# A change to a kernel

A Trainium2 kernel in raw Bass. Each change is traced through the code before it is run; then its result is given, and at the end why.

## The inputs

The reference program's inputs, by name, type and shape:

~~~text
x: float32 [12500, 256]
src: int32 [212500]
dst: int32 [212500]
edge_type_8: int32 [212500]
edge_weight: float32 [212500]
L0_gnn_weight: float32 [8, 8192]
L0_ffn_attention_mask: float32 [8, 1, 1, 512]
L0_ffn_wr: float32 [256, 1]
L0_ffn_br: float32 [1]
L0_ffn_w1: float32 [256, 1024]
L0_ffn_b1: float32 [1024]
L0_ffn_w2: float32 [1024, 256]
L0_ffn_b2: float32 [256]
L1_gnn_W: float32 [256, 256]
L1_gnn_att_src: float32 [4, 64]
L1_gnn_att_dst: float32 [4, 64]
L1_gnn_bias: float32 [256]
L1_ffn_Wg: float32 [256, 8]
L1_ffn_bg: float32 [8]
L1_ffn_W1: float32 [8, 256, 512]
L1_ffn_b1: float32 [8, 512]
L1_ffn_W2: float32 [8, 512, 256]
L1_ffn_b2: float32 [8, 256]
~~~

## The kernel

This version passes the check below. Parts that the changes do not touch are left out, as marked.

~~~python
from contextlib import ExitStack
import concourse.bass as bass
from concourse import mybir
F32 = mybir.dt.float32
I32 = mybir.dt.int32
ALU = mybir.AluOpType
ACT = mybir.ActivationFunctionType
AX = mybir.AxisListType
ds = bass.ds
P = 128
N = 12500
E = 212500
D = 256
HALVES = D // P
# ... lines 15 to 19 left out
HEADS, CH = 4, 64
# ... lines 21 to 27 stand in the diff
WIDE = SPAN * P
# ... lines 29 to 38 left out
AHEAD = 8
# ... lines 40 to 55 stand in the diff
BATCH = 32
# ... lines 57 to 63 stand in the diff
    for i in range(peel):
# ... lines 65 to 71 left out
def wait_past(eng, semaphore, n):
    if not isinstance(n, int) or n > 0:
        eng.wait_ge(semaphore, n)
def gnn_kernel(nc, a, out):
    ctx = ExitStack()
    def dram(name, shape, dt=F32):
        return nc.dram_tensor(name, shape, dt, kind="Internal").ap()
# ... lines 79 to 86 stand in the diff
    with ctx:
        in_use = []
        def sem(name):
            in_use.append(nc.alloc_semaphore(name=name))
            return in_use[-1]
# ... lines 92 to 95 left out
        def at(stack, name, shape, dt=F32):
            return stack.enter_context(nc.sbuf_tensor(name, shape, dt))
# ... lines 98 to 106 left out
        window = at(ctx, "window", [P, P])
# ... lines 108 to 113 left out
        with nc.Block() as block:
            @block.gpsimd
            def _(pool):
# ... lines 117 to 121 left out
                pool.affine_select(out=ident[:, :], in_=ident[:, :], compare_op=ALU.not_equal, fill=1.0,
                                   base=0, pattern=[[-1, P]], channel_multiplier=1).then_inc(made, 1)
            @block.vector
            def _(v):
                v.memset(ones[:, :], 1.0).then_inc(made_v, 1)
                v.wait_ge(made, 5)
                v.tensor_copy(window[:, :], iota_i[:, :]).then_inc(made_v, 1)
# ... lines 129 to 132 left out
        sums = at(sums_of, "sums", [P, HALVES, NR + P])
        gather_of = ExitStack()
        first = at(gather_of, "s2_first", [1, CHUNKS // 2 + 1], I32)
        index = at(gather_of, "s2_index", [P, CHUNKS], I32)
        local = at(gather_of, "s2_local", [P, CHUNKS + AHEAD])
        weight = at(gather_of, "s2_weight", [P, CHUNKS + AHEAD])
        with ExitStack() as st:
# ... lines 140 to 149 left out
            hT = at(st, "s1_hT", [P, 2, HALVES, P])
# ... lines 151 to 158 stand in the diff
            turned, hT_ready = sem("s1_turned"), sem("s1_hT_ready")
# ... lines 160 to 164 left out
            with nc.Block() as block:
                @block.sync
                def _(sp):
                    sp.dma_start(rel_w[:, :, :], a["rel_w"]).then_inc(w_in, 16)
                    def load(t, i, b):
                        sp.dma_start(xt[:, b, :], x_tiles[ds(t * P, P), :]).then_inc(x_in[b], 16)
                    load(0, 0, 0)
                    load(1, 0, 1)
                    sp.dma_start(index[:, :], a["type_chunk"]).then_inc(edges_in, 16)
                    sp.dma_start(source, a["src_chunk"]).then_inc(edges_in, 16)
                    sp.dma_start(ends, a["dst_chunk"]).then_inc(edges_in, 16)
                    sp.dma_start(chunk_first, a["dst_chunk"][0:1, :].broadcast_to([P, CHUNKS])).then_inc(edges_in, 16)
# ... lines 177 to 179 left out
                    with sp.Fori(0, PAIRS - 1) as i:
                        for b in range(2):
# ... lines 182 to 194 stand in the diff
                        pool.wait_ge(moments, t + 1)
# ... lines 196 to 202 stand in the diff
                    def norm(t, i, b):
# ... lines 204 to 209 left out
                        v.tensor_scalar(h[:, b, :], xt[:, b, :], mv[:, b, 0:1], rstd[:, b, :],
                                        ALU.subtract, ALU.mult).then_inc(normed, 1)
# ... lines 212 to 219 left out
                    def local_ends():
                        v.tensor_tensor(local[:, 0:CHUNKS], ends, chunk_first, ALU.subtract).then_inc(edges_done, 1)
# ... lines 222 to 227 left out
                    def step(t, i, b, left):
                        if left:
# ... lines 230 to 232 left out
                        if left == 1:
                            gather_index()
                            odd_up()
# ... lines 236 to 246 stand in the diff
                    def copy_hT(t, b):
                        act.wait_ge(turned, t + 1)
                        act.activation(hT[:, b, :, :], psT[b][:, :, :], ACT.Copy).then_inc(hT_ready, 1)
                    def step(t, i, b, left):
                        if left:
# ... lines 252 to 258 left out
                        act.dma_start(table_tiles[ds(t * P, P), :, :], rows[:, b, :, :]).then_inc(stored[b], 16)
                    copy_hT(0, 0)
                    by_tiles(act, step)
                    for b in range(2):
                        act.wait_ge(stored[b], 16 * PAIRS)
# ... lines 264 to 284 left out
        with ExitStack() as st:
# ... lines 286 to 289 left out
            cleared = sem("s2_cleared")
# ... lines 291 to 295 left out
            with nc.Block() as block:
# ... lines 297 to 309 left out
                def _(pool):
                    def gathers(i, g, first_pass):
# ... lines 312 to 314 left out
                        for s in range(g * GRP, (g + 1) * GRP):
                            pool.indirect_dma_start(
                                out=rows[:, s, :], out_offset=None, in_=rel_table[:, :],
                                in_offset=bass.IndirectOffsetOnAxis(ap=staged[:, 2 * s // SLOTS, s % (SLOTS // 2):s % (SLOTS // 2) + 1], axis=0),
# ... lines 319 to 378 left out
        with ExitStack() as st:
# ... lines 380 to 399 left out
            unturned, x1_done, stats_done, moments, guarded = sem("s3_unturned"), sem("s3_x1_done"), sem("s3_stats"), sem("s3_moments"), sem("s3_guarded")
# ... lines 401 to 607 left out
        b2 = at(ffn_of, "b2", [P, D])
# ... lines 609 to 612 left out
        with ExitStack() as st:
# ... lines 614 to 623 left out
            over = at(st, "s4_over", [P, NT])
            same = at(st, "s4_same", [P, NT])
            count = at(st, "s4_count", [P, DIGITS])
# ... lines 627 to 632 left out
            tile_i = at(st, "s4_tile_i", [P, 1], I32)
# ... lines 634 to 643 left out
            psC = bank(st, "s4_psC", DIGITS)
# ... lines 645 to 651 left out
            done, counted, total = sem("s4_done"), sem("s4_counted"), sem("s4_total")
            w_in, slots_made, marked, turned, prefixed, summed, hits, found, listed = (
# ... lines 654 to 658 left out
            with nc.Block() as block:
# ... lines 660 to 669 left out
                def _(pool):
                    pool.affine_select(out=upto[:, :], in_=ones[:, :], compare_op=ALU.is_ge, fill=0.0,
                                       base=0, pattern=[[1, P]], channel_multiplier=-1).then_inc(tri, 1)
                    pool.iota(digits_i[:, :], pattern=[[1, DIGITS]], base=1, channel_multiplier=0).then_inc(digits_made, 1)
                    pool.wait_ge(biased, 1)
                    pool.affine_select(out=logits[:, :], in_=logits[:, :], compare_op=ALU.is_ge, fill=-3.4e38,
                                       base=N - 1, pattern=[[-P, NT]], channel_multiplier=-1).then_inc(padded, 1)
# ... lines 677 to 994 left out
        sums = at(ctx, "sums8", [P, HALVES, NR + P])
# ... lines 996 to 1007 left out
        with ExitStack() as st:
# ... lines 1009 to 1038 left out
            psRC = st.enter_context(nc.psum_tensor("s8_psRC", [P, 512], F32))
# ... lines 1040 to 1082 left out
            rows_in, edges_made, edges_out = sem("s7_rows_in"), sem("s7_edges_made"), sem("s7_edges_out")
# ... lines 1084 to 1089 left out
            with nc.Block() as block:
# ... lines 1091 to 1143 left out
                def _(pool):
                    def gather(s, b):
                        pool.indirect_dma_start(out=rows[:, b * BATCH + s, :], out_offset=None, in_=xp_table[0:NR, :],
                                                in_offset=bass.IndirectOffsetOnAxis(ap=index[:, b, s:s + 1], axis=0)).then_inc(gathered[b], 16)
# ... lines 1148 to 1157 left out
                    for j in range(KR):
                        pool.indirect_dma_start(out=rows[:, BATCH + j, :], out_offset=None, in_=xp_table[0:NR, :],
                                                in_offset=bass.IndirectOffsetOnAxis(ap=tail_index[:, j:j + 1], axis=0)).then_inc(tail_in, 16)
# ... lines 1161 to 1298 left out
                def _(v):
# ... lines 1300 to 1457 left out
                    count = [0]
                    def then(ins):
                        count[0] += 1
                        ins.then_inc(step_done, 1)
                        v.wait_ge(step_done, count[0])
# ... lines 1463 to 1576 left out
        b2 = at(ctx, "exp_b2", [P, X, D])
        tile_row = at(ctx, "tile_row", [1, TILES], I32)
        tile_exp = at(ctx, "tile_exp", [1, TILES], I32)
        exp_in = sem("exp_in")
        with ExitStack() as st:
# ... lines 1582 to 1587 left out
            rstd = at(st, "s9_rstd", [P, 2, 2])
# ... lines 1589 to 1596 stand in the diff
            least_of = at(st, "s9_least_of", [P, 2, X, X])
            order = at(st, "s9_order", [P, 2, X, X])
# ... lines 1599 to 1614 stand in the diff
            def spare_columns(k, at_col, *shape):
                size = 1
                for n in shape:
                    size *= n
                view = sums[:, k, at_col:at_col + size]
                if len(shape) == 2:
                    return view.rearrange("p (a b) -> p a b", a=shape[0])
                return view.rearrange("p (a b c) -> p a b c", a=shape[0], b=shape[1])
# ... lines 1623 to 1635 stand in the diff
            psR = psGate[:, 0:4, :].rearrange("p (b j) x -> p b j x", b=2)
            psC = psGate[:, 4:12, :].rearrange("p (b j) x -> p b j x", b=2)
            psT = bank(st, "s11_psT", HALVES, P)
            psG = [bank(st, f"s11_psG{b}", H1 // P, P) for b in range(2)]
            psY = [bank(st, "s11_psY", D), psX[0][:, 0, :]]
            x_in, x3_out = [sem(f"s9_x_in{b}") for b in range(2)], [sem(f"s9_x3_out{b}") for b in range(3)]
# ... lines 1642 to 1652 stand in the diff
            tile_turned, tile_hT_ready, up_done, active, down_done, y_done = (sem(f"s11_{n}") for n in ("turned", "hT_ready", "up_done", "active", "down_done", "y_done"))
            def expert(eng, t):
                return eng.value_load(tile_exp[0:1, ds(t, 1)], min_val=0, max_val=X - 1)
            def tile_of(q):
                t = 2 * (q - OPEN)
                return t if t >= 0 else None
            def rest_of_tiles(eng, step):
                for t in range(SLOT_TILES, ALONE):
                    step(t, t // 2, t % 2, 2, t % RING, t // RING)
# ... lines 1662 to 1664 left out
                for s in range(RING):
                    step(TILES - RING + s, (TILES - RING + s) // 2, s % 2, min(2, RING - 1 - s), s, TILES // RING - 1)
            with nc.Block() as block:
                @block.sync
                def _(sp):
# ... lines 1670 to 1673 left out
                        sp.dma_start(out[2 * q * P:2 * (q + 1) * P, :].rearrange("(j p) d -> p j d", p=P), x3[:, q % 3, :, :]).then_inc(x3_out[q % 3], 16)
# ... lines 1675 to 1740 stand in the diff
                    pool.iota(limit_i[:, :], pattern=[[1, X]], base=3 - X, channel_multiplier=0).then_inc(const_i, 1)
                    def root(q):
                        pool.wait_ge(guarded, q + 1)
# ... lines 1744 to 1761 stand in the diff
                        add_to_out(t, t // 2, t % 2, 2, t % RING, t // RING)
# ... lines 1763 to 1780 stand in the diff
                @block.scalar
                def _(act):
                    def hold(q):
                        for k in range(HALVES):
                            act.activation(sums[:, k, 2 * q * P:2 * (q + 1) * P], sums[:, k, 2 * q * P:2 * (q + 1) * P], ACT.Identity,
                                           bias=bias[:, k:k + 1]).then_inc(held, 1)
                    def exp_below(q):
                        act.wait_ge(unturned, q + 1)
# ... lines 1789 to 1793 left out
                    def tokens(q):
                        if q >= MOVED:
                            act.wait_ge(scattered[q % MOVED], 64 * (q // MOVED))
                        act.activation(moved[:, q % MOVED, :, D].bitcast(I32), token_i[:, 2 * q:2 * q + 2], ACT.Copy).then_inc(tokens_in, 1)
# ... lines 1798 to 1806 left out
                    def gelu(t, b):
                        act.wait_ge(up_done, t + 1)
                        wait_past(act, down_done, t - 1)
                        for c in range(H1 // P):
                            g = act.activation(hid[:, b, c, :], psG[b][:, c, :], ACT.Gelu,
                                               bias=w1_now[:, b, HALVES * H1 + c:HALVES * H1 + c + 1])
                        g.then_inc(active, 1)
                    def step(t, i, b, left, s, r):
                        if left:
                            gelu(t + 1, 1 - b)
                        if left == 2:
# ... lines 1818 to 1820 left out
# ... lines 1821 to 1827 stand in the diff
                    act.wait_ge(made, 2 * MOVED)
                    for q in range(SLOTS9):
                        t = tile_of(q)
                        if t is not None:
                            gelu(t + 1, 1)
                            copy_tile_hT(t + 2, 0)
                        if q == OPEN - 1:
# ... lines 1835 to 1851 left out
                def _(pe):
# ... lines 1853 to 1904 left out
                    def down(t, b, k):
                        e = expert(pe, t)
                        pe.wait_ge(active, t + 1)
                        if isinstance(t, int) and t <= SLOT_TILES:
                            wait_past(pe, y_done, t)
                        else:
                            pe.wait_ge(y_done, t - 1)
                        pe.sem_inc(down_go, 1)
                        for c in range(H1 // P):
                            mm = pe.matmul(psY[k], hid[:, b, c, :], w2[:, ds(e, 1), c * D:(c + 1) * D].rearrange("p o n -> p (o n)"),
                                           start=(c == 0), stop=(c == H1 // P - 1))
                        mm.then_inc(down_done, 1)
                    def step(t, i, b, left, s, r, k=None):
                        if left:
                            up(t + 1, 1 - b)
                        if left == 2:
                            turn_tile(t + 2, (s + 2) % RING, r + s // 2)
# ... lines 1922 to 1928 stand in the diff
                            pe.wait_ge(exp_in, 16 * (2 * X + 1))
                            turn_tile(0, 0, 0)
                        if t is not None:
                            step(t, t // 2, 0, 2, t % RING, t // RING, 0)
                        if q < PAIRS:
                            turn(q)
                        if q + 2 < PAIRS:
# ... lines 1936 to 1948 left out
                def _(v):
# ... lines 1950 to 1973 left out
                    def normalise(q, j):
# ... lines 1975 to 1977 left out
                        v.tensor_scalar(moved[:, q % MOVED, j, 0:D], x3[:, q % 3, j, :], mv[:, q % 2, j, 0:1], rstd[:, q % 2, j:j + 1],
                                        ALU.subtract, ALU.mult).then_inc(normed, 1)
                    def score(q):
                        v.wait_ge(scored, q + 1)
                        if q > 1:
                            v.wait_ge(numbered, q - 1)
                        v.tensor_tensor(gate[:, q % 2, :, :], psR[:, q % 2, :, :], bg[:, :].unsqueeze(1).broadcast_to([P, 2, X]), ALU.add).then_inc(gated, 1)
# ... lines 1985 to 1989 left out
                    def earlier(q):
                        v.wait_ge(compared, q + 1)
                        v.tensor_tensor(least_of[:, :, :, :], least_of[:, :, :, :],
                                        lower[:, :, :].unsqueeze(1).broadcast_to([P, 2, X, X]), ALU.mult).then_inc(ordered, 1)
                    def against(q):
                        v.wait_ge(ordered, q + 1)
                        v.tensor_tensor(order[:, :, :, :], least_of[:, :, :, :],
                                        least_of[:, :, :, :].rearrange("p q i j -> p q j i"), ALU.subtract).then_inc(differed, 1)
                    def choose(q):
                        v.wait_ge(differed, q + 1)
                        v.tensor_reduce(rank[:, q % 2, :, :], order[:, :, :, :], AX.X, ALU.add).then_inc(ranked, 1)
                    def mark(q):
                        v.wait_ge(ranked, q + 1)
                        v.tensor_tensor(mask[:, q % 2, :, :], rank[:, q % 2, :, :], limit[:, :].unsqueeze(1).broadcast_to([P, 2, X]), ALU.is_lt).then_inc(masked, 1)
                    def count_first(q):
# ... lines 2005 to 2012 stand in the diff
                        v.tensor_tensor(place[:, q % 2, :, :], psC[:, q % 2, 0:2, :], counts[:, q % 2, :, :], ALU.add).then_inc(assigned, 1)
# ... lines 2014 to 2024 stand in the diff
                    def two_places(q):
                        v.wait_ge(chosen, q + 1)
                        v.tensor_reduce(both[:, q % 2, :], place[:, q % 2, :, :], AX.X, ALU.add).then_inc(summed, 1)
                        v.tensor_reduce(second[:, q % 2, :], place[:, q % 2, :, :], AX.X, ALU.max).then_inc(summed, 1)
                    def note(q):
                        v.wait_ge(summed, 2 * q + 2)
                        v.tensor_copy(slots[:, 2 * q:2 * q + 2, 1], second[:, q % 2, :]).then_inc(placed, 1)
                        v.tensor_tensor(slots[:, 2 * q:2 * q + 2, 0], both[:, q % 2, :], second[:, q % 2, :], ALU.subtract).then_inc(placed, 1)
                    steps = [0]
                    def then(ins):
                        steps[0] += 1
# ... lines 2036 to 2067 stand in the diff
                        wait_past(v, active, t - 1)
                        v.sem_inc(w1_go, 1)
                        v.tensor_copy(w1_now[:, b, :], w1_b1[:, ds(e, 1), :].rearrange("p o n -> p (o n)")).then_inc(w1_ready, 1)
                    def result(t, i, b, s, k):
                        e = expert(v, t)
# ... lines 2073 to 2090 stand in the diff
                    stats(0, 1)
# ... lines 2092 to 2094 left out
                    for q in range(SLOTS9):
                        t = tile_of(q)
                        more, one, three = q + 1 < PAIRS, 0 <= q - 1 < PAIRS, 0 <= q - 3 < PAIRS
# ... lines 2098 to 2142 left out
                        if t is not None:
                            first_weights(t + 3, 1)
# ... lines 2145 to 2160 stand in the diff
def lay_out(x, src, dst, edge_type_8, edge_weight, L0_gnn_weight, L0_ffn_wr, L0_ffn_br, L0_ffn_w1, L0_ffn_b1,
# ... lines 2162 to 2217 left out
~~~

## The check

Each version is built for the chip and then run in the instruction-level simulator with its race detector on. The run must end, and the outputs must be finite and agree with the reference within bounds. A version can fail by a data race, a semaphore race, a deadlock, NaN or inf, wrong values, a read of memory that it has not written, or a refusal by the build. The simulator fills memory that was never written with NaN and refuses most reads of bytes that still belong to an earlier tile.

## Change 1, to the kernel above

~~~diff
--- before.py
+++ after.py
@@ -21,7 +21,7 @@
 X, H1 = 8, 512
 NT = -(-N // P)
 NR = NT * P
-NP = NR + 4 * P
+NP = NR + 2 * P
 ROW = -(-(-(-E // P)) // P) * P
 CHUNKS = ROW
 SPAN = 2
@@ -40,16 +40,16 @@
 SLOTS = 64
 PAIRS = NT // 2
 RING = 4
-A_PAIRS = 15
-GROUP_END = [A_PAIRS, PAIRS]
-GROUP_CAP = [2 * P * (A_PAIRS + 1), 2 * P * (PAIRS - A_PAIRS + 1)]
-GROUP_TILES = [4 * A_PAIRS + 2 * X - 2, 4 * (PAIRS - A_PAIRS) + 2 * X - 2]
-TILES = sum(GROUP_TILES)
-LATE = 4
-SLOTS9 = PAIRS + LATE
-OPEN = A_PAIRS + LATE + 1
+CAP = NR + 2 * P
+GROUP_END = [7, 16, 25, PAIRS]
+PORTIONS = len(GROUP_END)
+TILES = 2 * NT + 2 * X
+TILES_TO = [4 * n - X + 1 for n in GROUP_END[:-1]] + [TILES]
+TILES_FROM = [0] + TILES_TO[:-1]
+SLOTS9 = PAIRS + 4
+OPEN = GROUP_END[0] + 4
 SLOT_TILES = 2 * (SLOTS9 - OPEN)
-ALONE = -(-GROUP_TILES[0] // RING) * RING
+ALONE = -(-TILES_FROM[-1] // RING) * RING
 EXT = D + 2 * HEADS
 MEAN, VAR, UNDER = D, D + 1, D + 2
 KEPT = 4
@@ -57,7 +57,7 @@
 BATCHES = CHUNKS // BATCH
 LANDED = 16 * BATCH
 SCALED = 4
-MOVED = 6
+MOVED = 5
 DIGITS = 7
 CUT, GOES, BACK, NEW, TIMES = range(5)
 def by_tiles(eng, step, pairs=PAIRS, peel=1):
@@ -79,8 +79,8 @@
     rel_table = dram("rel_table", [R * NR, D])
     x2_rows = dram("x2_rows", [NR + P, D + 3])
     xp_table = dram("xp_table", [NR + P, EXT])
-    exp_rows = [dram(f"exp_rows{g}", [X * GROUP_CAP[g] + X * P, EXT]) for g in range(2)]
-    blank_rows = [dram(f"blank_rows{g}", [3 * P, EXT]) for g in range(2)]
+    exp_rows = dram("exp_rows", [X * CAP + X * P, EXT])
+    blank_rows = dram("blank_rows", [3 * P, EXT])
     edge_rows = dram("edge_rows", [CHUNKS, 5, P])
     whole_rows = dram("whole_rows", [BATCHES, HEADS * BATCH])
     tail_rows = dram("tail_rows", [CHUNKS + 1, HEADS])
@@ -151,8 +151,8 @@
             rows = at(st, "s1_rows", [P, 2, R, D])
             psT = [bank(st, f"s1_psT{b}", HALVES, P) for b in range(2)]
             psO = [bank(st, f"s1_psO{k}", R * P, banks=2) for k in range(HALVES)]
-            blank = at(st, "s1_blank", [P, 2, 2, EXT])
-            blank_i = at(st, "s1_blank_i", [P, 2, 2], I32)
+            blank = at(st, "s1_blank", [P, 2, EXT])
+            blank_i = at(st, "s1_blank_i", [P, 2], I32)
             blank_ids, cleared, blank_made, blanks_out = sem("s1_blank_ids"), sem("s1_cleared"), sem("s1_blank_made"), sem("s1_blanks_out")
             w_in, x_in = sem("s1_w_in"), [sem(f"s1_x_in{b}") for b in range(2)]
             stats_done, stats_seen, moments, rstd_step, normed = sem("s1_stats"), sem("s1_stats_seen"), sem("s1_moments"), sem("s1_rstd_step"), sem("s1_normed")
@@ -182,13 +182,12 @@
                             sp.wait_ge(normed, 2 * i + b + 1)
                             load(2 * i + b + 2, i + 1, b)
                     sp.wait_ge(blank_made, 1)
-                    for g in range(2):
-                        left = exp_rows[g][X * GROUP_CAP[g]:X * GROUP_CAP[g] + X * P, :].rearrange("(j k p) d -> p j k d", k=2, p=P)
-                        for m in range(3):
-                            sp.dma_start(blank_rows[g][m * P:(m + 1) * P, :], blank[:, g, m % 2, :]).then_inc(blanks_out, 16)
-                        for k in range(2):
-                            sp.dma_start(left[:, :, k, :], blank[:, g, k, :].unsqueeze(1).broadcast_to([P, X // 2, EXT])).then_inc(blanks_out, 16)
-                    sp.wait_ge(blanks_out, 16 * 10)
+                    left = exp_rows[X * CAP:X * CAP + X * P, :].rearrange("(j k p) d -> p j k d", k=2, p=P)
+                    for m in range(3):
+                        sp.dma_start(blank_rows[m * P:(m + 1) * P, :], blank[:, m % 2, :]).then_inc(blanks_out, 16)
+                    for k in range(2):
+                        sp.dma_start(left[:, :, k, :], blank[:, k, :].unsqueeze(1).broadcast_to([P, X // 2, EXT])).then_inc(blanks_out, 16)
+                    sp.wait_ge(blanks_out, 16 * 5)
                 @block.gpsimd
                 def _(pool):
                     def step(t, i, b, left):
@@ -196,7 +195,7 @@
                         pool.tensor_tensor(ve[:, b, :], mv[:, b, 1:2], eps[:, :], ALU.add).then_inc(rstd_step, 1)
                         pool.wait_ge(rstd_step, 2 * t + 1)
                         pool.tensor_tensor(rstd[:, b, :], ve[:, b, :], neg_half[:, :], ALU.pow).then_inc(rstd_step, 1)
-                    pool.iota(blank_i[:, :, :], pattern=[[2 * P, 2], [P, 2]], base=NR, channel_multiplier=1).then_inc(blank_ids, 1)
+                    pool.iota(blank_i[:, :], pattern=[[P, 2]], base=NR, channel_multiplier=1).then_inc(blank_ids, 1)
                     by_tiles(pool, step)
                 @block.vector
                 def _(v):
@@ -236,11 +235,11 @@
                         if not left:
                             local_ends()
                             pair_nodes()
-                    v.memset(blank[:, :, :, :], 0.0).then_inc(cleared, 1)
+                    v.memset(blank[:, :, :], 0.0).then_inc(cleared, 1)
                     norm(0, 0, 0)
                     v.wait_ge(cleared, 1)
                     v.wait_ge(blank_ids, 1)
-                    v.tensor_copy(blank[:, :, :, D].bitcast(I32), blank_i[:, :, :]).then_inc(blank_made, 1)
+                    v.tensor_copy(blank[:, :, D].bitcast(I32), blank_i[:, :]).then_inc(blank_made, 1)
                     by_tiles(v, step)
                 @block.scalar
                 def _(act):
@@ -1589,8 +1588,8 @@
             hT = at(st, "s9_hT", [P, 2, HALVES, P])
             lower = at(st, "s9_lower", [P, X, X])
             upto = at(st, "s9_upto", [P, P])
-            base_i = at(st, "s9_base_i", [P, 2, X], I32)
-            base = at(st, "s9_base", [P, 2, X])
+            base_i = at(st, "s9_base_i", [P, X], I32)
+            base = at(st, "s9_base", [P, X])
             limit_i = at(st, "s9_limit_i", [P, X], I32)
             limit = at(st, "s9_limit", [P, X])
             gate = at(st, "s9_gate", [P, 2, 2, X])
@@ -1599,16 +1598,19 @@
             rank = at(st, "s9_rank", [P, 2, 2, X])
             mask = at(st, "s9_mask", [P, 2, 2, X])
             counts = at(st, "s9_counts", [P, 2, 2, X])
-            count = at(st, "s9_count", [P, 2, X])
+            count = at(st, "s9_count", [1, PORTIONS, X])
             place = at(st, "s9_place", [P, 2, 2, X])
             both = at(st, "s9_both", [P, 2, 2])
             second = at(st, "s9_second", [P, 2, 2])
             slots = at(st, "s9_slots", [P, NT, 2], I32)
             moved = at(st, "s9_moved", [P, MOVED, 2, EXT])
-            fill = at(st, "s10_fill", [1, 2, X], I32)
+            fill = at(st, "s10_fill", [1, X], I32)
             many_i = at(st, "s10_many_i", [1, X], I32)
             many = at(st, "s10_many", [1, X])
             end = at(st, "s10_end", [1, X])
+            leap = at(st, "s10_leap", [1, X])
+            room = at(st, "s10_room", [1, X])
+            taken = at(st, "s10_taken", [1, PORTIONS, X + 1])
             ids = at(st, "s11_ids", [P, RING], I32)
             lower_i = iota_i[:, 0:X * X].rearrange("p (i j) -> p i j", i=X)
             token_i = logits[:, :].bitcast(I32)
@@ -1623,13 +1625,16 @@
             tile_rows = spare_columns(0, 0, RING, EXT)
             tile_hT = spare_columns(0, RING * EXT, 2, HALVES, P)
             hid = spare_columns(0, RING * EXT + 2 * D, 2, H1 // P, P)
-            y = spare_columns(0, RING * EXT + 2 * D + 2 * H1, RING, D)
             w1_now = spare_columns(1, 0, 2, HALVES * H1 + H1 // P)
-            table_at = 2 * (HALVES * H1 + H1 // P)
-            over = [sums[0:1, 1, table_at:table_at + n * X].rearrange("p (t x) -> p t x", x=X) for n in GROUP_TILES]
-            table_at += max(GROUP_TILES) * X
-            tile_i, exp_f, begin = (sums[0:1, 1, table_at + k * TILES:table_at + (k + 1) * TILES] for k in range(3))
-            tile_i = tile_i.bitcast(I32)
+            y_at = [(0, RING * EXT + 2 * D + 2 * H1)] + [(1, 2 * (HALVES * H1 + H1 // P) + k * D) for k in range(RING - 1)]
+            y = [sums[:, k, at_col:at_col + D] for k, at_col in y_at]
+            over, exp_f, begin = [], [], []
+            for g in range(PORTIONS):
+                n = TILES_TO[g] - TILES_FROM[g]
+                table_at = y_at[0][1] + D if g == 0 else OPEN * 2 * P + 2 * P
+                over.append(sums[0:1, 0, table_at:table_at + n * X].rearrange("p (t x) -> p t x", x=X))
+                exp_f.append(sums[0:1, 0, table_at + n * X:table_at + n * (X + 1)])
+                begin.append(sums[0:1, 0, table_at + n * (X + 1):table_at + n * (X + 2)])
             psX = [bank(st, f"s9_psX{b}", 2, D) for b in range(2)]
             psH = bank(st, "s9_psH", 2, D)
             psGate = bank(st, "s9_psGate", 12, X)
@@ -1642,11 +1647,11 @@
             held, unturned, part_done, least_done, below_done, x3_done = (sem(f"s9_{n}") for n in ("held", "unturned", "part_done", "least_done", "below_done", "x3_done"))
             stats_done, moments, guarded, rooted, normed, turned, hT_ready, scored = (sem(f"s9_{n}") for n in ("stats_done", "moments", "guarded", "rooted", "normed", "turned", "hT_ready", "scored"))
             gated, compared, ordered, differed, ranked, masked = (sem(f"s9_{n}") for n in ("gated", "compared", "ordered", "differed", "ranked", "masked"))
-            numbered, assigned, counted, restarted, chosen, summed, placed = (sem(f"s9_{n}") for n in ("numbered", "assigned", "counted", "restarted", "chosen", "summed", "placed"))
+            numbered, assigned, counted, chosen, summed, placed = (sem(f"s9_{n}") for n in ("numbered", "assigned", "counted", "chosen", "summed", "placed"))
             const_i, const, made, tokens_in = sem("s9_const_i"), sem("s9_const"), sem("s9_made"), sem("s9_tokens_in")
             scattered = [sem(f"s9_scattered{b}") for b in range(MOVED)]
             filled, tiles_made, step_done, blanks_out = sem("s10_filled"), sem("s10_tiles_made"), sem("s10_step_done"), sem("s10_blanks_out")
-            numbers_made = sem("s10_numbers_made")
+            group_counted, taken_made = sem("s10_group_counted"), sem("s10_taken_made")
             rows_in, y_out = [sem(f"s11_rows_in{b}") for b in range(RING)], [sem(f"s11_y_out{b}") for b in range(2)]
             out_go, ids_kept = sem("s11_out_go"), sem("s11_ids_kept")
             w1_go, w1_ready, down_go, y_go = (sem(f"s11_{n}") for n in ("w1_go", "w1_ready", "down_go", "y_go"))
@@ -1675,66 +1680,62 @@
                     def load_expert(e):
                         sp.dma_start(w1_b1[:, e, :], a["exp_w1_b1"][:, e, :]).then_inc(exp_in, 16)
                         sp.dma_start(w2[:, e, :], a["exp_w2"][:, e, :]).then_inc(exp_in, 16)
-                    def blanks(g):
-                        cap = GROUP_CAP[g]
-                        sp.wait_ge(filled, g + 1)
+                    def blanks():
+                        sp.wait_ge(filled, 1)
                         for e in range(X):
-                            row = sp.value_load(fill[0:1, g, e:e + 1], min_val=0, max_val=X * cap - 2 * P)
-                            sp.dma_start(exp_rows[g][ds(row, 2 * P), :], blank_rows[g][ds(((row + (P - 1)) & (P - 1)) + 1, 2 * P), :]).then_inc(blanks_out, 16)
+                            row = sp.value_load(fill[0:1, e:e + 1], min_val=0, max_val=X * CAP - 2 * P)
+                            sp.dma_start(exp_rows[ds(row, 2 * P), :], blank_rows[ds(((row + (P - 1)) & (P - 1)) + 1, 2 * P), :]).then_inc(blanks_out, 16)
                     def group_in(g):
                         done = GROUP_END[g]
                         for b in range(MOVED):
                             sp.wait_ge(scattered[b], 64 * len(range(b, done, MOVED)))
                         for b in range(3):
                             sp.wait_ge(x3_out[b], 16 * len(range(b, done, 3)))
-                        sp.wait_ge(blanks_out, 16 * X * (g + 1))
                         sp.wait_ge(tiles_made, g + 1)
-                    def load_tile(t, g, s):
+                    def load_tile(t, s):
                         if not isinstance(t, int) or t >= RING:
                             sp.wait_ge(ids_kept, t - RING + 1)
-                        cap = GROUP_CAP[g]
-                        row = sp.value_load(tile_row[0:1, ds(t, 1)], min_val=0, max_val=X * cap + X * P - P)
-                        sp.dma_start(tile_rows[:, s, :], exp_rows[g][ds(row, P), :]).then_inc(rows_in[s], 16)
+                        row = sp.value_load(tile_row[0:1, ds(t, 1)], min_val=0, max_val=X * CAP + X * P - P)
+                        sp.dma_start(tile_rows[:, s, :], exp_rows[ds(row, P), :]).then_inc(rows_in[s], 16)
                     load(0)
                     load(1)
                     for q in range(SLOTS9):
                         t = tile_of(q)
-                        if q == OPEN - 2:
-                            group_in(0)
-                            for k in range(RING - 1):
-                                load_tile(k, 0, k)
                         if t is not None and t > 0:
-                            load_tile(t + 3, 0, (t + 3) % RING)
+                            load_tile(t + 3, (t + 3) % RING)
                         if q + 2 < PAIRS:
                             sp.wait_ge(part_done, q + 1)
                             load(q + 2)
-                        if q % 2 == 0 and 1 <= q // 2 <= X:
-                            load_expert(q // 2 - 1)
-                        if q == 2 * X + 1:
+                        if q < X:
+                            load_expert(q)
+                        if q == X:
                             sp.dma_start(b2[:, :, :].rearrange("p x d -> p (x d)"), a["exp_b2"].broadcast_to([P, X * D])).then_inc(exp_in, 16)
                         if q < PAIRS:
                             store(q)
-                        if q == A_PAIRS + 2:
-                            blanks(0)
+                        if q == GROUP_END[0] + 2:
+                            group_in(0)
+                            for k in range(RING):
+                                load_tile(k, k)
+                        for g in range(1, PORTIONS - 1):
+                            if q == GROUP_END[g] + 3:
+                                group_in(g)
                         if q == SLOTS9 - 1:
-                            blanks(1)
+                            blanks()
                         if t is not None:
-                            if t == 0:
-                                load_tile(3, 0, 3)
-                            load_tile(t + 4, 0, t % RING)
-                    for t in range(SLOT_TILES + 3, GROUP_TILES[0]):
-                        load_tile(t, 0, t % RING)
-                    group_in(1)
-                    for t in range(GROUP_TILES[0], ALONE):
-                        load_tile(t, 1, t % RING)
+                            load_tile(t + 4, t % RING)
+                    for t in range(SLOT_TILES + 3, TILES_FROM[-1]):
+                        load_tile(t, t % RING)
+                    group_in(PORTIONS - 1)
+                    sp.wait_ge(blanks_out, 16 * X)
+                    for t in range(TILES_FROM[-1], ALONE):
+                        load_tile(t, t % RING)
                     with sp.Fori(ALONE // RING, TILES // RING) as i:
                         for s in range(RING):
-                            load_tile(i * RING + s, 1, s)
+                            load_tile(i * RING + s, s)
                 @block.gpsimd
                 def _(pool):
                     pool.iota(lower_i[:, :, :], pattern=[[1, X], [-1, X]], base=0, channel_multiplier=0).then_inc(const_i, 1)
-                    for g in range(2):
-                        pool.iota(base_i[:, g, :], pattern=[[GROUP_CAP[g], X]], base=0, channel_multiplier=0).then_inc(const_i, 1)
+                    pool.iota(base_i[:, :], pattern=[[CAP, X]], base=0, channel_multiplier=0).then_inc(const_i, 1)
                     pool.affine_select(out=upto[:, :], in_=ones[:, :], compare_op=ALU.is_gt, fill=0.0,
                                        base=0, pattern=[[1, P]], channel_multiplier=-1).then_inc(const_i, 1)
                     pool.iota(token_i, pattern=[[P, NT]], base=0, channel_multiplier=1).then_inc(const_i, 1)
@@ -1744,18 +1745,21 @@
                         if q > 1:
                             pool.wait_ge(normed, 2 * q - 2)
                         pool.tensor_tensor(rstd[:, q % 2, :], ve[:, q % 2, :], neg_half[:, 0:1].broadcast_to([P, 2]), ALU.pow).then_inc(rooted, 1)
-                    def scatter(q):
-                        pool.wait_ge(tokens_in, q + 1)
-                        pool.wait_ge(placed, 2 * q + 2)
-                        for j in range(2):
-                            for k in range(2):
-                                pool.indirect_dma_start(out=exp_rows[int(q >= A_PAIRS)][:, :], in_=moved[:, q % MOVED, j, :], in_offset=None,
-                                                        out_offset=bass.IndirectOffsetOnAxis(ap=slots[:, 2 * q + j, k:k + 1], axis=0)).then_inc(scattered[q % MOVED], 16)
+                    def scatter(q, j):
+                        if j == 0:
+                            pool.wait_ge(tokens_in, q + 1)
+                            pool.wait_ge(placed, 2 * q + 2)
+                        for k in range(2):
+                            pool.indirect_dma_start(out=exp_rows[:, :], in_=moved[:, q % MOVED, j, :], in_offset=None,
+                                                    out_offset=bass.IndirectOffsetOnAxis(ap=slots[:, 2 * q + j, k:k + 1], axis=0)).then_inc(scattered[q % MOVED], 16)
                     def add_to_out(t, i, b, left, s, r):
                         pool.wait_ge(ids_kept, t + 1)
-                        wait_past(pool, y_out[b], 16 * i)
+                        if isinstance(t, int) and t <= TILES_FROM[-1]:
+                            wait_past(pool, y_out[1 - b], 16 * ((t + 1) // 2))
+                        else:
+                            pool.wait_ge(y_out[b], 16 * i)
                         pool.sem_inc(out_go, 1)
-                        pool.indirect_dma_start(out=out[:, :], in_=y[:, s, :], in_offset=None,
+                        pool.indirect_dma_start(out=out[:, :], in_=y[s], in_offset=None,
                                                 out_offset=bass.IndirectOffsetOnAxis(ap=ids[:, s:s + 1], axis=0),
                                                 compute_op=ALU.add).then_inc(y_out[b], 16)
                     def add_tile(t):
@@ -1763,18 +1767,16 @@
                     root(0)
                     for q in range(SLOTS9):
                         t = tile_of(q)
-                        if t is not None and t > 0:
-                            add_tile(t - 1)
-                        if 0 <= q - LATE < PAIRS:
-                            scatter(q - LATE)
-                        if q == A_PAIRS:
-                            pool.wait_ge(unturned, A_PAIRS + 2)
-                            pool.iota(tile_i, pattern=[[1, TILES]], base=0, channel_multiplier=0).then_inc(numbers_made, 1)
                         if t is not None:
                             add_tile(t)
                         if q + 1 < PAIRS:
                             root(q + 1)
-                    add_tile(SLOT_TILES - 1)
+                        if 0 <= q - 3 < PAIRS:
+                            scatter(q - 3, 0)
+                        if t is not None:
+                            add_tile(t + 1)
+                        if 0 <= q - 3 < PAIRS:
+                            scatter(q - 3, 1)
                     rest_of_tiles(pool, add_to_out)
                     for b in range(2):
                         pool.wait_ge(y_out[b], 16 * (TILES // 2))
@@ -1821,7 +1823,7 @@
                     exp_below(0)
                     exp_below(1)
                     hold(2)
-                    act.wait_ge(const_i, 6)
+                    act.wait_ge(const_i, 5)
                     for m in range(MOVED):
                         for j in range(2):
                             act.activation(moved[:, m, j, D + 1:EXT], window[:, 0:EXT - D - 1], ACT.Copy).then_inc(made, 1)
@@ -1922,7 +1924,7 @@
                         down(t, b, b if k is None else k)
                     unturn(0)
                     unturn(1)
-                    pe.wait_ge(const_i, 6)
+                    pe.wait_ge(const_i, 5)
                     for q in range(SLOTS9):
                         t = tile_of(q)
                         if q == OPEN - 1:
@@ -2005,8 +2007,6 @@
                         v.wait_ge(numbered, q + 1)
                         if q > 0:
                             v.wait_ge(counted, 2 * q)
-                        if q == A_PAIRS:
-                            v.wait_ge(restarted, 1)
                         v.tensor_tensor(counts[:, q % 2, 1, :], counts[:, q % 2, 0, :], psC[:, q % 2, 2, :], ALU.add).then_inc(counted, 1)
                     def assign(q):
                         v.wait_ge(counted, 2 * q + 1)
@@ -2014,11 +2014,13 @@
                     def count_on(q):
                         v.wait_ge(assigned, q + 1)
                         after = counts[:, (q + 1) % 2, 0, :]
+                        v.tensor_tensor(after, counts[:, q % 2, 1, :], psC[:, q % 2, 3, :], ALU.add).then_inc(counted, 1)
                         if q + 1 in GROUP_END:
-                            after = count[:, GROUP_END.index(q + 1), :]
-                        v.tensor_tensor(after, counts[:, q % 2, 1, :], psC[:, q % 2, 3, :], ALU.add).then_inc(counted, 1)
-                        if q + 1 == A_PAIRS:
-                            v.tensor_copy(counts[:, (q + 1) % 2, 0, :], base[:, 1, :]).then_inc(restarted, 1)
+                            v.wait_ge(counted, 2 * q + 2)
+                            v.tensor_tensor(count[:, GROUP_END.index(q + 1), :], counts[0:1, (q + 1) % 2, 0, :], base[0:1, :],
+                                            ALU.subtract).then_inc(group_counted, 1)
+                        if q + 1 == PAIRS:
+                            v.tensor_copy(fill[:, :], counts[0:1, (q + 1) % 2, 0, :]).then_inc(filled, 1)
                     def of_chosen(q):
                         v.wait_ge(assigned, q + 1)
                         v.tensor_tensor(place[:, q % 2, :, :], place[:, q % 2, :, :], mask[:, q % 2, :, :], ALU.mult).then_inc(chosen, 1)
@@ -2036,32 +2038,38 @@
                         ins.then_inc(step_done, 1)
                         v.wait_ge(step_done, steps[0])
                     def tiles_of_group(g):
-                        v.wait_ge(counted, 2 * GROUP_END[g])
-                        v.tensor_copy(fill[:, g, :], count[0:1, g, :]).then_inc(filled, 1)
-                        then(v.tensor_tensor(many[:, :], count[0:1, g, :], base[0:1, g, :], ALU.subtract))
-                        then(v.tensor_scalar(many_i[:, :], many[:, :], float(P - 1), None, ALU.add))
-                        then(v.tensor_scalar(many_i[:, :], many_i[:, :], P.bit_length() - 1, None, ALU.logical_shift_right))
+                        shift = P.bit_length() - 1
+                        v.wait_ge(group_counted, g + 1)
+                        then(v.tensor_scalar(many_i[:, :], count[:, g, :], 0.0 if g + 1 < PORTIONS else float(P - 1), None, ALU.add))
+                        then(v.tensor_scalar(many_i[:, :], many_i[:, :], shift, None, ALU.logical_shift_right))
                         then(v.tensor_copy(many[:, :], many_i[:, :]))
-                        then(v.tensor_scalar(many[:, :], many[:, :], 1.0, None, ALU.add))
+                        then(v.tensor_tensor(leap[:, :], many[:, :], taken[:, g, 1:X + 1], ALU.subtract))
+                        then(v.tensor_tensor(many[:, :], many[:, :], taken[:, g, 0:X], ALU.subtract))
+                        if g + 1 == PORTIONS:
+                            then(v.tensor_scalar(many[:, :], many[:, :], 1.0, None, ALU.add))
+                            then(v.tensor_scalar(leap[:, :], leap[:, :], 1.0, None, ALU.add))
                         then(v.tensor_tensor_scan(end[:, :], ones[0:1, 0:X], many[:, :], 0.0, ALU.mult, ALU.add))
+                        if g + 1 < PORTIONS:
+                            n = TILES_TO[g] - TILES_FROM[g]
+                            then(v.tensor_tensor(room[:, :], many[:, :], end[:, :], ALU.subtract))
+                            then(v.tensor_scalar(room[:, :], room[:, :], float(n), 0.0, ALU.add, ALU.max))
+                            then(v.tensor_tensor(room[:, :], room[:, :], many[:, :], ALU.min))
+                            then(v.tensor_tensor(taken[:, g + 1, 0:X], taken[:, g, 0:X], room[:, :], ALU.add))
                     def experts_of_tiles(g):
-                        n = GROUP_TILES[g]
-                        of = slice(0, n)
-                        if g == 0:
-                            v.wait_ge(numbers_made, 1)
-                        then(v.tensor_tensor(over[g], tile_i[:, of].unsqueeze(2).broadcast_to([1, n, X]),
+                        n = TILES_TO[g] - TILES_FROM[g]
+                        then(v.tensor_tensor(over[g], window[0:1, 0:n].unsqueeze(2).broadcast_to([1, n, X]),
                                              end[:, :].unsqueeze(1).broadcast_to([1, n, X]), ALU.is_ge))
-                        then(v.tensor_reduce(exp_f[:, of], over[g], AX.X, ALU.add))
-                        then(v.tensor_tensor(over[g], over[g], many[:, :].unsqueeze(1).broadcast_to([1, n, X]), ALU.mult))
+                        then(v.tensor_reduce(exp_f[g], over[g], AX.X, ALU.add))
+                        then(v.tensor_tensor(over[g], over[g], leap[:, :].unsqueeze(1).broadcast_to([1, n, X]), ALU.mult))
                     def rows_of_tiles(g):
-                        n = GROUP_TILES[g]
-                        of, to = slice(0, n), slice(g * GROUP_TILES[0], g * GROUP_TILES[0] + n)
-                        then(v.tensor_reduce(begin[:, of], over[g], AX.X, ALU.add))
-                        then(v.tensor_tensor(begin[:, of], tile_i[:, of], begin[:, of], ALU.subtract))
-                        then(v.tensor_scalar(begin[:, of], begin[:, of], float(P), None, ALU.mult))
-                        then(v.scalar_tensor_tensor(out=tile_row[:, to], in0=exp_f[:, of], scalar=float(GROUP_CAP[g]), in1=begin[:, of],
+                        n = TILES_TO[g] - TILES_FROM[g]
+                        to = slice(TILES_FROM[g], TILES_TO[g])
+                        then(v.tensor_reduce(begin[g], over[g], AX.X, ALU.add))
+                        then(v.tensor_tensor(begin[g], window[0:1, 0:n], begin[g], ALU.subtract))
+                        then(v.tensor_scalar(begin[g], begin[g], taken[:, g, 0:1], float(P), ALU.add, ALU.mult))
+                        then(v.scalar_tensor_tensor(out=tile_row[:, to], in0=exp_f[g], scalar=float(CAP), in1=begin[g],
                                                     op0=ALU.mult, op1=ALU.add))
-                        v.tensor_scalar(tile_exp[:, to], exp_f[:, of], float(X - 1), None, ALU.min).then_inc(tiles_made, 1)
+                        v.tensor_scalar(tile_exp[:, to], exp_f[g], float(X - 1), None, ALU.min).then_inc(tiles_made, 1)
                     def first_weights(t, b):
                         e = expert(v, t)
                         wait_past(v, up_done, t - 1)
@@ -2073,18 +2081,20 @@
                         v.wait_ge(down_done, t + 1)
                         wait_past(v, y_out[b], 16 * i - 16)
                         v.sem_inc(y_go, 1)
-                        v.tensor_tensor(y[:, s, :], psY[k], b2[:, ds(e, 1), :].rearrange("p o n -> p (o n)"), ALU.add).then_inc(y_done, 1)
+                        v.tensor_tensor(y[s], psY[k], b2[:, ds(e, 1), :].rearrange("p o n -> p (o n)"), ALU.add).then_inc(y_done, 1)
                         v.tensor_copy(ids[:, s:s + 1], tile_rows[:, s, D:D + 1].bitcast(I32)).then_inc(ids_kept, 1)
                     def step(t, i, b, left, s, r):
                         if left == 2:
                             first_weights(t + 2, b)
                         result(t, i, b, s, b)
-                    v.wait_ge(const_i, 6)
+                    v.wait_ge(const_i, 5)
                     v.tensor_scalar(lower[:, :, :], lower_i[:, :, :], 0.5, None, ALU.is_gt).then_inc(const, 1)
-                    v.tensor_copy(base[:, :, :], base_i[:, :, :]).then_inc(const, 1)
-                    v.tensor_copy(counts[:, 0, 0, :], base_i[:, 0, :]).then_inc(const, 1)
+                    v.tensor_copy(base[:, :], base_i[:, :]).then_inc(const, 1)
+                    v.tensor_copy(counts[:, 0, 0, :], base_i[:, :]).then_inc(const, 1)
                     v.tensor_copy(limit[:, :], limit_i[:, :]).then_inc(const, 1)
+                    v.memset(taken[:, :, :], 0.0).then_inc(taken_made, 1)
                     v.wait_ge(const, 4)
+                    v.wait_ge(taken_made, 1)
                     positive(0)
                     residual(0)
                     stats(0, 0)
@@ -2145,16 +2155,14 @@
                         if one:
                             choose(q - 1)
                             mark(q - 1)
-                        if q == GROUP_END[0] + 2:
-                            tiles_of_group(0)
-                            experts_of_tiles(0)
-                        if q == GROUP_END[0] + 3:
-                            rows_of_tiles(0)
-                        if q == GROUP_END[1] + 2:
-                            tiles_of_group(1)
-                            experts_of_tiles(1)
-                        if q == GROUP_END[1] + 3:
-                            rows_of_tiles(1)
+                        for g in range(PORTIONS):
+                            if q == GROUP_END[g] + 2:
+                                tiles_of_group(g)
+                                experts_of_tiles(g)
+                                if g in (0, PORTIONS - 1):
+                                    rows_of_tiles(g)
+                            if q == GROUP_END[g] + 3 and 0 < g < PORTIONS - 1:
+                                rows_of_tiles(g)
                         if t is not None:
                             result(t + 1, t // 2, 1, (t + 1) % RING, 0)
                     rest_of_tiles(v, step)
~~~

### Trace

1. Hunks in order.
- `NP` shrinks by 2·P; its users are left out.
- Constants: NT=98, NR=12544, PAIRS=49, CAP=12800, TILES=212, TILES_TO=[21,57,93,212], TILES_FROM=[0,21,57,93], SLOTS9=53, OPEN=11, SLOT_TILES=84, ALONE=96; MOVED=5.
- One `exp_rows`, `blank_rows`, `blank`, `blank_i`; stage 1 `blanks_out` counts to 16·5.
- `base`, `count`, `fill` reshaped; new `leap`, `room`, `taken`.
- `y` becomes four views of `sums`; `over`, `exp_f`, `begin` move into `sums[0:1, 0]`.
- Semaphores `restarted` and `numbers_made` go; `group_counted` and `taken_made` come; `const_i` waits 5.
- SP: `blanks` once, `group_in` per portion, earlier expert loads.
- Pool: `scatter` split by j at lag 3, new `y_out` wait in `add_to_out`.
- Vector: `count_on` and the tile tables rewritten.

2. Counts. Pool increments `const_i` for `lower_i`, `base_i`, `upto`, `token_i`, `limit_i`: 5. Stage 1 issues 3+2 DMAs: 80. `exp_in` gets 16 expert DMAs plus `b2` by q=8: 16·17, before PE waits at q=10. All match.

3. Columns of `sums` against live pairs. Pair q owns columns 256q to 256q+255. EXT=264. In half 0, `tile_rows` ends at 1056, `tile_hT` at 1568, `hid` at 2592, `y[0]` at 2848. In half 1, `w1_now` ends at 2056 and `y[1..3]` at 2824. Table 0 spans 2848 to 2848+21·10=3058, inside pair 11. It is written at q=9, when pairs up to q+1=10 have reached the vector `residual`. Is pair 11 consumed by then? The removed passing wait at q=15 was `unturned ≥ 17`, that is q+2, so `unturn` runs two pairs ahead: `unturn(0)`, `unturn(1)`, then q+2 per slot. `exp_below` has the same lead and waits `unturned`. Whether the vector engine has seen `unturned ≥ 12` when it writes `over[0]` rests on lines 2098 to 2142, which are left out.

4. Other tables start at 11·256+256=3072 and end at 3432 (n=36) and 4262 (n=119, at q=51); those pairs are long consumed. `window[0:1, 0:n]` needs n ≤ 128; 119 fits. It was written from `iota_i` in the first block. `tile_rows` loads at q=9 cover pairs 0 to 4, behind `group_in(0)`.

5. `count_on`. At q=6, `counted ≥ 14` precedes the read of `counts[0:1, 1, 0]`. At q=48 the wait for 98 also precedes the `fill` copy. The later overwrite of that slot by `count_on(q+2)` comes from the same engine after `assigned` waits. `taken` is cleared and waited through `taken_made`. `count` is now `[1, PORTIONS, X]`, and every operand sits on partition 0.

6. Tile arithmetic. After 7 pairs there are 3584 assignments. The floors sum to at least 21, since the remainders total at most 8·127=1016 and 3584−1016=2568 > 20·128. So the 21 tiles of portion 0 are all full. Portion 1: 8192 assignments give at least 57, minus 21 taken leaves 36. Portion 2 gives 93. The row for tile i of expert e is e·CAP + P·(i − Σ leap + taken[0]), with leap[x] = full[x] − taken[x+1]. The sum telescopes to i − begin_e + taken[e], which is correct. In the last portion, Σ(ceil+1) ≤ 196+7+8=211 < 212, and the +1 on `leap` keeps the telescoping. Overflow tiles have e=8: offset = i − end + taken[8]=0, landing in the left rows. The total is at least 204, so at most 8 overflow tiles, inside X·P rows. The shift is applied to the I32 `many_i` as before.

7. DRAM sharing. Tiles are now loaded from `exp_rows` while later scatters still write into the same tensor. The loaded rows are full rows scattered before `group_in(g)`; later scatters land at higher places of each expert. The byte ranges are disjoint. `blanks()` at q=52 writes rows from `fill` on, also disjoint from every scatter, and `blanks_out ≥ 128` precedes tile 93.

8. SP gating. At slot q the highest load is t+4 with t=2(q−11). Tile 21 is loaded at q=20 as t+3, after `group_in(1)` at q=19. Tile 57 comes at q=38, after q=28. The last slot loads 86, then 87 to 92, then `group_in(3)`. At q=11, t=0 skips t+3, and tile 3 came at q=9. Each tile is loaded once.

9. Cycles. `group_in(1)` at SP q=19 needs pairs 0 to 15 scattered (pool q=18) and `tiles_made ≥ 2` from vector q=19. Vector q=19 needs loads up to pair 20 and tile 19. `load(21)` precedes `group_in(1)` in that slot, and tile 19 was loaded at its start. Does vector read `tile_exp[21]` too early? `first_weights(t+3)` at q=19 is tile 19; tile 21 comes at q=20, after `rows_of_tiles(1)`. That write is followed by no wait on `tiles_made` on the vector engine, though many instructions intervene and `result` reads other entries at once; the passing code's `rows_of_tiles(1)` had that same next neighbour, which alone closes nothing, but the entries read (17) are disjoint from 21 to 56. For tile 21, `first_weights` follows waits whose chain passes through lines left out. `group_in(0)` at q=9 needs pool q=9 `scatter(6)`, which needs `placed` for pair 6 from vector near q=9; it depends on loads up to 10, issued in an earlier slot.

10. Exact semaphore values. `scattered[b]` waits 64·count at `group_in(1)`: for b=1, pairs 1, 6, 11 give 192, while pair 16 (b=1) is scattered at pool q=19, possibly concurrently. Can pair 16's increments fill the count? ACT `tokens(16)` waits `scattered[1] ≥ 192` first and `scatter(16, 0)` waits `tokens_in`, so those increments follow 192. `x3_out[b]`: `store(16..19)` are issued before `group_in(1)`, which waits 16·6 for b=0 (pairs 0 to 15) while `store(18)` is in flight. Slot q%3 is rewritten only after its earlier store, through vector lines left out; the passing code waited with the same overshoot.

11. `add_to_out`. For t ≤ 93 the wait is `y_out[1−b] ≥ 16·((t+1)//2)`: t=1 waits 16 on `y_out[0]` (tile 0); t=2 waits 16 on `y_out[1]` (tile 1). Each accumulate is fully serial behind t−1, hence behind all earlier ones. The Trainium skill, "DMA: Bandwidth & Descriptors", says accumulating DMAs beside other accesses of the same bytes lose writes; this wait removes overlap where portions lack a blank separator. From t=94, `y_out[b] ≥ 16i` covers t−2; adjacent tiles of different experts are split by the +1 blank tile. With one id pair, blank tile and partial tile of one expert differ by P in row; a following expert with zero remaining tiles would put two blank tiles together. That is data dependent. Tile 93 serialises behind 92.

12. `y[s]` reuse: `result` waits `y_out[b] ≥ 16i−16`, tile t−4. `y[3]` ends in pair 11 at 2824 and is first written at q=12, after `unturn(11)`.

13. Weighing. Counts, telescoping and gating checks close on printed lines; the cycle checks pass in part through lines left out. No fault is certain. The riskiest new access is the write of `over[0]` into pair 11's columns at q=9, closed only if unseen vector waits reach `unturned ≥ 12`; the offset chosen stays just under pair 12, consistent with that lead. Next come overlapped loads from `exp_rows`, closed by `sp.wait_ge(scattered[b], ...)` in `group_in`, and adjacent blank tiles. The forecast is a pass, with a data race the likeliest alternative.

Verdict before the run: it passes the check (chance of passing: 62 in 100).

### Result

The version failed with a data race.

~~~text
RaceCondition: Single-core race (core 0)
WRITE(sums8) without proper synchronization with prior op READ(sums8) which is PE instruction #10082, but this WRITE is only synchronized with PE instructions through #10077.
Prior Instruction I-21992 :  PE Matmult wait:S[s9_least_done]>=10 out=[dt.float32@s9_psX1_set:[[512, 128], [64, 4], [1, 32]]] in=[dt.float32@ident_set:[[128, 128], [1, 128]], dt.float32@sums8_set+2816:[[25344, 128], [1, 128]]] start_tensor_calc=True stop_tensor_calc=True is_transpose=True tile_size=(128, 128) tile_position=(0, 0) 
Current Instruction I-29245 : DVE TensorTensor wait:S[s10_step_done]>=10 out=[dt.float32@sums8_set+2848:[[25344, 1], [1, 168]]] in=[dt.float32@window_set:[[128, 1], [1, 21], [0, 8]], dt.float32@s10_end_set:[[8, 1], [0, 21], [1, 8]]] op=AluOpType.is_ge  update:S[s10_step_done]++1
~~~

## Trying a fix

Step 3 left this open. The write of 168 elements at `sums8_set+2848` is `over[0]`; the PE transpose reading from +2816 is likely `unturn(11)`. `table_at` for portion 0 needs 210 columns that are consumed at q=9; those of `hid`, 1568 to 1777 in pair 6, are.

~~~diff
--- before.py
+++ after.py
@@ -1632,5 +1632,5 @@
             for g in range(PORTIONS):
                 n = TILES_TO[g] - TILES_FROM[g]
-                table_at = y_at[0][1] + D if g == 0 else OPEN * 2 * P + 2 * P
+                table_at = RING * EXT + 2 * D if g == 0 else OPEN * 2 * P + 2 * P
                 over.append(sums[0:1, 0, table_at:table_at + n * X].rearrange("p (t x) -> p t x", x=X))
                 exp_f.append(sums[0:1, 0, table_at + n * X:table_at + n * (X + 1)])
~~~

Pair 6 was likely read by PE slots earlier, behind waits the vector engine has already passed. The new risk is `hid`: `gelu(0)` overwrites these columns, but only after `up_done`, which depends on tile 0, loaded after `tiles_made`. No wait is added, so no cycle arises. Later tables from 3072 are written at q=18 or later. A second fault in the blank tiles or the overlapped loads may still show. Chance of passing: 75 in 100.

The patched version passed the check.

The pass confirms that columns 1568 to 1777 of half 0 are free for portion 0's table at q=9; it was not run on a chip. That pair 6 was read behind waits already passed is likely, from left-out lines. This cures the fault without a new wait and gives up none of the change. The table now shares columns with `hid`, so `gelu(0)` must come after it; `sp.wait_ge(tiles_made, g + 1)`, ahead of the load of tile 0, gives that order.

## Why change 1 failed

The rule: a vector write into columns of `sums` must be ordered by semaphore after PE's read of them. The Trainium skill, "Trainium Architecture — The Big Picture", says engines synchronise only through semaphores, so a chip could overwrite partition 0 before PE reads it (not run). Before the change, `pool.wait_ge(unturned, A_PAIRS + 2)`, the iota raising `numbers_made` and `v.wait_ge(numbers_made, 1)` gave that order for tables that ended at column 3927 of half 1, in pair 15. The change also moved portion 0's table forward, into pair 11, relative to the slot that writes it. Keeping the chain in its old form, `unturned ≥ GROUP_END[0] + 2`, would have covered only pairs 0 to 8 and not this table.

The trace in hindsight. Step 3 reached the right columns, then read the deleted guard only as timing: "The removed passing wait at q=15 was `unturned ≥ 17`, that is q+2, so `unturn` runs two pairs ahead". A lead in PE's program does not order a vector write. The count 17 also covers pairs 0 to 16 only, that is up to pair q + 1 at q = 15, so the deleted wait does not show a lead of two pairs. No step listed `v.wait_ge(numbers_made, 1)` as the link that carried this wait to the vector engine, though the diff prints the whole chain being removed and no added line waits on `unturned`. The deleted wait stood on the Pool engine, ahead of its own write of `tile_i`, so it showed nothing about what the vector engine had seen by itself. At q = 9 the new table needed pairs up to q + 2, and no printed vector line waits for that.

Step 13 named this access as riskiest, yet passed it because "the offset chosen stays just under pair 12, consistent with that lead", resting the verdict on unseen waits. Part of step 10 leaned on the passing code's behaviour. The adjacent blank tiles of step 11 stand unchanged in the patched version.

To carry over. When a change deletes a helper instruction and its semaphore, list every wait that reached another engine through it, and work out the last block that each wait covers. Where scratch is carved out of a buffer that another engine still reads, find the wait on the writing engine that covers the last overlapped block; a usual lead of the reader is no such wait.
